# Start-up rework for the first sample: transpose banks, beta-add copies, split adapter-load semaphores and prologue order

A Trainium2 kernel in raw Bass, reviewed for correctness before it was run.

## The reference

~~~python
import numpy as np
import jax
import jax.numpy as jnp
def _softmax(x, axis=-1):
    return jax.nn.softmax(x, axis=axis)
def _gelu(x):
    return jax.nn.gelu(x, approximate=True)
def _silu(x):
    return jax.nn.silu(x)
def _sigmoid(x):
    return jax.nn.sigmoid(x)
def _layernorm(x, axis=-1, eps=1e-05):
    m = jnp.mean(x, axis=axis, keepdims=True)
    v = jnp.var(x, axis=axis, keepdims=True)
    return (x - m) / jnp.sqrt(v + eps)
def _scatter_add(tgt, idx, src, axis=0):
    return tgt.at[idx].add(src)
def _segment_sum(src, seg, n):
    return jax.ops.segment_sum(src, seg, n)
kernel_name = 'mk_cond_resid_d2_seqx_r2_25264b'
def setup_inputs(seed: int=0):
    np.random.seed(seed)
    _w = jnp.asarray
    def _rec_inputs():
        import jax
        import jax.numpy as jnp
        _rk = jax.random.key(seed)
        x = -7.109e-05 + 0.9999 * jax.random.normal(jax.random.fold_in(_rk, 1), (32, 512, 512), jnp.float32)
        _lenS = 512 - jax.random.randint(jax.random.fold_in(_rk, 7), (32,), 0, max(1, 512 // 4) + 1, jnp.int32)
        _lenS2 = 512 - jax.random.randint(jax.random.fold_in(_rk, 8), (32,), 0, max(1, 512 // 4) + 1, jnp.int32)
        itok_B_0_8 = jax.random.randint(jax.random.fold_in(_rk, 11), (32,), 0, 9, jnp.int32)
        itok_B_0_30 = jax.random.randint(jax.random.fold_in(_rk, 12), (32,), 0, 31, jnp.int32)
        return (x, itok_B_0_8, itok_B_0_30)
    x, itok_B_0_8, itok_B_0_30 = _rec_inputs()
    def _L0_cond_setup():
        import jax, jax.numpy as jnp
        import numpy as np
        LN_EPS = 1e-05
        key = jax.random.key(seed)
        ks = jax.random.split(key, 8)
        B, S, H, A, L = (32, 1024, 512, 128, 10)
        return {'hidden_states': jax.random.normal(ks[0], (B, S, H), dtype=jnp.float32), 'language_ids': jax.random.randint(ks[1], (B,), 0, L, dtype=jnp.int64), 'W1': jax.random.normal(ks[2], (L, H, A), dtype=jnp.float32) * (1.0 / np.sqrt(H)), 'b1': jnp.zeros((L, A), dtype=jnp.float32), 'W2': jax.random.normal(ks[3], (L, A, H), dtype=jnp.float32) * (1.0 / np.sqrt(A)), 'b2': jnp.zeros((L, H), dtype=jnp.float32), 'gamma': jnp.ones((L, H), dtype=jnp.float32), 'beta': jnp.zeros((L, H), dtype=jnp.float32)}
    _L0_cond_all = _L0_cond_setup()
    _L0_cond_in = {k: v for k, v in _L0_cond_all.items() if k in ('W1', 'b1', 'W2', 'b2', 'gamma', 'beta')}
    del _L0_cond_all
    def _L1_cond_setup():
        import jax, jax.numpy as jnp
        import numpy as np
        C, I, O = (32, 512, 512)
        B, T = (64, 256)
        key = jax.random.key(seed)
        kx, kc, kw, kb = jax.random.split(key, 4)
        x = jax.random.normal(kx, (B, T, I), dtype=jnp.float32)
        cat_ids = jax.random.randint(kc, (B,), 0, C)
        W = 0.02 * jax.random.normal(kw, (C, I, O), dtype=jnp.float32)
        b = jnp.zeros((C, O), dtype=jnp.float32)
        return {'x': x, 'cat_ids': cat_ids, 'W': W, 'b': b}
    _L1_cond_all = _L1_cond_setup()
    _L1_cond_in = {k: v for k, v in _L1_cond_all.items() if k in ('W', 'b')}
    del _L1_cond_all
    return {'x': x, 'itok_B_0_8': itok_B_0_8, 'itok_B_0_30': itok_B_0_30, 'L0_cond_W1': _L0_cond_in['W1'], 'L0_cond_b1': _L0_cond_in['b1'], 'L0_cond_W2': _L0_cond_in['W2'], 'L0_cond_b2': _L0_cond_in['b2'], 'L0_cond_gamma': _L0_cond_in['gamma'], 'L0_cond_beta': _L0_cond_in['beta'], 'L1_cond_W': _L1_cond_in['W'], 'L1_cond_b': _L1_cond_in['b']}
def reference(x, itok_B_0_8, itok_B_0_30, L0_cond_W1, L0_cond_b1, L0_cond_W2, L0_cond_b2, L0_cond_gamma, L0_cond_beta, L1_cond_W, L1_cond_b):
    import jax
    import jax.numpy as jnp
    def _L0_cond_ref(hidden_states, language_ids, W1, b1, W2, b2, gamma, beta):
        import jax, jax.numpy as jnp
        import numpy as np
        LN_EPS = 1e-05
        w1 = W1[language_ids]
        w2 = W2[language_ids]
        h = jnp.einsum('bsh,bha->bsa', hidden_states, w1) + b1[language_ids][:, None, :]
        h = jax.nn.relu(h)
        adapted = jnp.einsum('bsa,bah->bsh', h, w2) + b2[language_ids][:, None, :]
        x = hidden_states + adapted
        mean = jnp.mean(x, axis=-1, keepdims=True)
        var = jnp.mean(jnp.square(x - mean), axis=-1, keepdims=True)
        normed = (x - mean) * jax.lax.rsqrt(var + LN_EPS)
        return normed * gamma[language_ids][:, None, :] + beta[language_ids][:, None, :]
    def _L1_cond_ref(x, cat_ids, W, b):
        import jax, jax.numpy as jnp
        import numpy as np
        C, I, O = (32, 512, 512)
        B, T = (64, 256)
        selected_W = W[cat_ids]
        selected_b = b[cat_ids]
        if x.ndim == 2:
            return jnp.einsum('bi,bio->bo', x, selected_W) + selected_b
        return jnp.einsum('bti,bio->bto', x, selected_W) + selected_b[:, None, :]
    x = x + _L0_cond_ref(x, itok_B_0_8, L0_cond_W1, L0_cond_b1, L0_cond_W2, L0_cond_b2, L0_cond_gamma, L0_cond_beta)
    x = x + _L1_cond_ref(x, itok_B_0_30, L1_cond_W, L1_cond_b)
    return x
_drawn_inputs = setup_inputs
def setup_inputs(seed=0):
    import zlib
    import numpy as np
    out = dict(_drawn_inputs(seed))
    spreads = {'L0_cond_b1': (0.0, 0.1),
     'L0_cond_b2': (0.0, 0.1),
     'L0_cond_gamma': (1.0, 0.2),
     'L0_cond_beta': (0.0, 0.1),
     'L1_cond_b': (0.0, 0.1)}
    factors = {}
    for name, (base, spread) in spreads.items():
        noise = np.random.default_rng([zlib.crc32(name.encode()), seed]).standard_normal(out[name].shape)
        drawn = base * np.exp(spread * noise) if base else spread * noise
        out[name] = jnp.asarray(drawn.astype(out[name].dtype))
    for name, factor in factors.items():
        out[name] = (out[name] * factor).astype(out[name].dtype)
    return out
~~~

## The kernel before

This version passed the check below.

~~~python
import concourse.bass as bass
from concourse import mybir
from contextlib import ExitStack
class Step:
    def __init__(self, h, p):
        self.h, self.p = h, p
    def next(self):
        return Step(self.h + (self.p + 1) // 2, (self.p + 1) % 2)
    def sample(self, back):
        return 2 * self.h + (self.p - back)
    def pairs(self, back):
        return self.h + (self.p - back) // 2
    def count(self, per, back, more):
        return (2 * per) * self.h + (per * (self.p - back) + more)
    def since(self, k):
        return 2 * self.h + self.p >= k if isinstance(self.h, int) else k <= 2
def adapter_then_conditional_linear(nc, x, lang_ids, cat_ids, W1, b1, W2, b2, gamma, beta, W, b, out):
    F32 = mybir.dt.float32
    F32R = mybir.dt.float32r
    I32 = mybir.dt.int32
    ALU = mybir.AluOpType
    ACT = mybir.ActivationFunctionType
    S, T, H = x.shape
    L, _, A = W1.shape
    G = W.shape[0]
    P = 128
    NT = T // P
    NC = H // P
    NP = 2 * NC + 1
    EPS = 1e-5
    assert A == P and NT == 4 and NC == 4 and S % 2 == 0
    x_rows = x.rearrange("s (p t) h -> s p t h", t=NT)
    out_rows = out.rearrange("s (p t) h -> s p t h", t=NT)
    w1_rows = W1.rearrange("l (c p) a -> l p c a", p=P)
    w_rows = W.rearrange("g (c p) o -> g p c o", p=P)
    ctx = ExitStack()
    with ctx:
        def sb(name, shape, dt=F32):
            return ctx.enter_context(nc.sbuf_tensor(name, shape, dt))
        def bank(name):
            return ctx.enter_context(nc.psum_tensor(name, [P, 512], F32))
        def sem(name):
            return ctx.enter_context(nc.semaphore(name))
        x_tok = [sb(f"x_tok{i}", [P, NT, H]) for i in range(2)]
        w1_raw = [sb(f"w1_raw{i}", [P, NC, A]) for i in range(2)]
        w2_raw = [sb(f"w2_raw{i}", [P, H]) for i in range(2)]
        w_raw = [sb(f"w_raw{i}", [P, NC, H]) for i in range(2)]
        b2_bc = [sb(f"b2_bc{i}", [P, H]) for i in range(2)]
        b_bc = [sb(f"b_bc{i}", [P, H]) for i in range(2)]
        params = [sb(f"params{i}", [P, NP]) for i in range(2)]
        xT_hi = sb("xT_hi", [P, NC, T], F32R)
        xT_lo = sb("xT_lo", [P, NC, T], F32R)
        xT_beta = [sb(f"xT_beta{i}", [P, NC, T]) for i in range(2)]
        w1_hi = [sb(f"w1_hi{i}", [P, NC, A], F32R) for i in range(2)]
        w1_lo = [sb(f"w1_lo{i}", [P, NC, A], F32R) for i in range(2)]
        w2_hi = [sb(f"w2_hi{i}", [P, H], F32R) for i in range(2)]
        w2_lo = [sb(f"w2_lo{i}", [P, H], F32R) for i in range(2)]
        hT_hi = sb("hT_hi", [P, T], F32R)
        hT_lo = sb("hT_lo", [P, T], F32R)
        y = sb("y", [P, NT, H])
        y_sum = sb("y_sum", [P, NT])
        neg_mean = sb("neg_mean", [P, NT])
        sq_sum = sb("sq_sum", [P, NT])
        std = sb("std", [P, NT])
        r0 = sb("r0", [P, NT])
        var_eps = sb("var_eps", [P, NT])
        newton = sb("newton", [P, NT])
        newton2 = sb("newton2", [P, NT])
        rstd = sb("rstd", [P, NT])
        neg_mean_rstd = sb("neg_mean_rstd", [P, NT])
        norm = sb("norm", [P, NT, H])
        x1T_hi = [sb(f"x1T_hi{i}", [P, NC, T], F32R) for i in range(2)]
        x1T_lo = [sb(f"x1T_lo{i}", [P, NC, T], F32R) for i in range(2)]
        w_hi = [sb(f"w_hi{i}", [P, NC, H], F32R) for i in range(2)]
        w_lo = [sb(f"w_lo{i}", [P, NC, H], F32R) for i in range(2)]
        out_half = [sb(f"out_half{i}", [P, NT // 2, H]) for i in range(2)]
        ident = sb("ident", [P, P])
        eps = sb("eps", [P, 1])
        zeros = sb("zeros", [P, P])
        spare = sb("spare", [P, 4])
        ids = sb("ids", [1, 2, S], I32)
        param_rows = sb("param_rows", [L * NP, P])
        param_table = sb("param_table", [P, L, NP])
        x_bank = [bank(f"x_bank{i}") for i in range(2)]
        n_bank = [bank(f"n_bank{i}") for i in range(2)]
        d_bank = [bank(f"d_bank{i}") for i in range(2)]
        o_bank = [bank(f"o_bank{i}") for i in range(2)]
        def norm_bank(k, c):
            return [*n_bank, *(n_bank if k.since(2) else o_bank)][c]
        def down_bank(k, t):
            return [d_bank[1], *(x_bank if k.since(1) else o_bank), d_bank[0]][t]
        lang_in = sem("lang_in")
        cat_in = sem("cat_in")
        rows_in = sem("rows_in")
        x0_left_in = sem("x0_left_in")
        x_in = [sem(f"x_in{i}") for i in range(2)]
        adapter_in = [sem(f"adapter_in{i}") for i in range(2)]
        params_in = [sem(f"params_in{i}") for i in range(2)]
        w_in = [sem(f"w_in{i}") for i in range(2)]
        b_in = [sem(f"b_in{i}") for i in range(2)]
        stored = [sem(f"stored{i}") for i in range(2)]
        table_turned = sem("table_turned")
        xT_done = sem("xT_done")
        up_done = sem("up_done")
        down_done = sem("down_done")
        nT_done = sem("nT_done")
        linear_done = sem("linear_done")
        w12_hi_done = sem("w12_hi_done")
        xT_copied = sem("xT_copied")
        norm_act_done = sem("norm_act_done")
        x1_hi_done = sem("x1_hi_done")
        w_hi_done = sem("w_hi_done")
        relu_done = sem("relu_done")
        h_hi_done = sem("h_hi_done")
        sq_done = sem("sq_done")
        std_done = sem("std_done")
        zeros_done = sem("zeros_done")
        first_w12_hi_done = sem("first_w12_hi_done")
        table_done = sem("table_done")
        xT_lo_done = sem("xT_lo_done")
        norm_dve_done = sem("norm_dve_done")
        x1_done = sem("x1_done")
        x1_lo_done = sem("x1_lo_done")
        h_lo_done = sem("h_lo_done")
        y_done = sem("y_done")
        mean_done = sem("mean_done")
        stat_done = sem("stat_done")
        rstd_only_done = sem("rstd_only_done")
        rstd_done = sem("rstd_done")
        out_done = sem("out_done")
        ident_done = sem("ident_done")
        w12_lo_done = sem("w12_lo_done")
        first_beta_done = sem("first_beta_done")
        diag_done = sem("diag_done")
        x_b2_done = sem("x_b2_done")
        w_lo_done = sem("w_lo_done")
        OUT_CREDIT = 2
        STORE_CREDIT = 16
        block = ctx.enter_context(nc.Block())
        @block.sync
        def _(sp):
            def sample_id(which, s, count):
                return sp.value_load(ids[0:1, which, bass.ds(s, 1)], min_val=0, max_val=count - 1)
            def load_x(s, p):
                sp.dma_start(x_tok[p][:, :, :], x_rows[bass.ds(s, 1)].rearrange("o p t h -> p (o t) h")
                             ).then_inc(x_in[p], 16)
            def load_adapter(lang, p):
                sp.dma_start(w1_raw[p][:, :, :], w1_rows[bass.ds(lang, 1)].rearrange("o p c a -> p (o c) a")
                             ).then_inc(adapter_in[p], 16)
                sp.dma_start(w2_raw[p][:, :], W2[bass.ds(lang, 1)].rearrange("o a h -> (o a) h")
                             ).then_inc(adapter_in[p], 16)
                sp.dma_start(b2_bc[p][:, :], b2[bass.ds(lang, 1)].to_broadcast([P, H])
                             ).then_inc(adapter_in[p], 16)
            def load_params(lang, p):
                sp.dma_start(params[p][:, :], param_table[:, bass.ds(lang, 1), :].rearrange("p o n -> p (o n)")
                             ).then_inc(params_in[p], 16)
            def load_w(g, p):
                sp.dma_start(w_raw[p][:, :, :], w_rows[bass.ds(g, 1)].rearrange("o p c h -> p (o c) h")
                             ).then_inc(w_in[p], 16)
            def load_b(g, p):
                sp.dma_start(b_bc[p][:, :], b[bass.ds(g, 1)].to_broadcast([P, H])).then_inc(b_in[p], 16)
            def store(k, back, half, lo=0, hi=2):
                sp.wait_ge(out_done, k.count(NT, back, 2 * half + hi + OUT_CREDIT))
                dst = out_rows[bass.ds(k.sample(back), 1)].rearrange("o p t h -> p (o t) h")
                sp.dma_start(dst[:, 2 * half + lo:2 * half + hi, :], out_half[half][:, lo:hi, :]
                             ).then_inc(stored[half], 16)
            def step(h, p, loads=True, w_load=True, turn=True, linear=True):
                k, q = Step(h, p), 1 - p
                if w_load:
                    cat_w = sample_id(1, k.sample(0), G)
                if turn:
                    cat_b = sample_id(1, k.sample(1), G)
                if loads:
                    lang = sample_id(0, k.sample(-1), L)
                    if k.since(1):
                        sp.wait_ge(y_done, k.count(NT, 0, 0))
                    load_x(k.sample(-1), q)
                    load_adapter(lang, q)
                if turn:
                    if k.since(2):
                        sp.wait_ge(out_done, k.count(NT, 2, OUT_CREDIT))
                    load_b(cat_b, q)
                if linear:
                    store(k, 2, 0)
                if loads:
                    if k.since(1):
                        sp.wait_ge(x1_done, k.count(NC, 0, 0))
                    load_params(lang, q)
                if w_load:
                    if k.since(2):
                        sp.wait_ge(w_lo_done, k.count(1, 1, 0))
                    load_w(cat_w, p)
                if linear:
                    store(k, 2, 1)
            sp.dma_start(ids[0:1, 0, :], lang_ids.rearrange("(o s) -> o s", o=1)).then_inc(lang_in, 16)
            left, right = slice(0, H // 2), slice(H // 2, H)
            sp.dma_start(x_tok[0][:, :, left], x_rows[0, :, :, left]).then_inc(x0_left_in, 16)
            for rows, at in ((gamma, 0), (beta, L * NC)):
                sp.dma_start(param_rows[at:at + L * NC, :], rows.rearrange("l (c p) -> (l c) p", p=P)
                             ).then_inc(rows_in, 16)
            sp.dma_start(param_rows[2 * L * NC:L * NP, :], b1).then_inc(rows_in, 16)
            sp.dma_start(x_tok[0][:, :, right], x_rows[0, :, :, right]).then_inc(x_in[0], 16)
            sp.dma_start(ids[0:1, 1, :], cat_ids.rearrange("(o s) -> o s", o=1)).then_inc(cat_in, 16)
            sp.wait_ge(lang_in, 16)
            lang0 = sample_id(0, 0, L)
            load_adapter(lang0, 0)
            sp.wait_ge(table_done, 3)
            load_params(lang0, 0)
            sp.wait_ge(cat_in, 16)
            step(0, 0, turn=False, linear=False)
            step(0, 1, linear=False)
            with sp.Fori(1, S // 2 - 1) as h:
                step(h, 0)
                step(h, 1)
            step(S // 2 - 1, 0)
            step(S // 2 - 1, 1, loads=False)
            step(S // 2, 0, loads=False, w_load=False)
            last = Step(S // 2, 1)
            store(last, 2, 0)
            store(last, 2, 1, 0, 1)
            store(last, 2, 1, 1, 2)
            sp.wait_ge(stored[0], 16 * S + STORE_CREDIT)
            sp.wait_ge(stored[1], 16 * (S + 1) + STORE_CREDIT)
        @block.gpsimd
        def _(pool):
            pool.memset(ident[:, :], 0.0).then_inc(ident_done, 1)
            pool.memset(eps[:, :], EPS).then_inc(ident_done, 1)
            pool.wait_ge(ident_done, 2)
            pool.affine_select(out=ident[:, :], in_=ident[:, :], compare_op=ALU.not_equal, fill=1.0,
                               base=0, pattern=[[-1, P]], channel_multiplier=1).then_inc(ident_done, 1)
            def split_w12(k, back, p, first=False):
                if first:
                    pool.wait_ge(first_w12_hi_done, 1)
                else:
                    pool.wait_ge(w12_hi_done, k.count(2, back, -1))
                pool.tensor_tensor(w1_lo[p][:, :, :], w1_raw[p][:, :, :], w1_hi[p][:, :, :].bitcast(F32),
                                   ALU.subtract).then_inc(w12_lo_done, 1)
                if first:
                    pool.wait_ge(first_w12_hi_done, 2)
                else:
                    pool.wait_ge(w12_hi_done, k.count(2, back, 0))
                pool.tensor_tensor(w2_lo[p][:, :], w2_raw[p][:, :], w2_hi[p][:, :].bitcast(F32),
                                   ALU.subtract).then_inc(w12_lo_done, 1)
            def step(h, p, adapter=True, turn=True, follow=True):
                k, q = Step(h, p), 1 - p
                if turn:
                    pool.wait_ge(w_in[q], 16 * k.pairs(1) + 16)
                    raw = w_raw[q][:, :, :]
                    blocks = bass.AP(raw.tensor, raw.offset, [[NC * H, P], [H + P, NC], [1, P]])
                    pool.tensor_tensor(blocks, blocks,
                                       ident[:, :].rearrange("p (o n) -> p o n", o=1).to_broadcast([P, NC, P]),
                                       ALU.add).then_inc(diag_done, 1)
                if adapter:
                    pool.wait_ge(xT_done, k.count(NC, 0, NC))
                    for t in range(NT):
                        pool.tensor_tensor(x_tok[p][:, t, :], x_tok[p][:, t, :], b2_bc[p][:, :],
                                           ALU.add).then_inc(x_b2_done, 1)
                if turn:
                    for c in range(NC):
                        pool.wait_ge(w_hi_done, k.count(NC, 1, c + 1))
                        ins = pool.tensor_tensor(w_lo[q][:, c, :], w_raw[q][:, c, :],
                                                 w_hi[q][:, c, :].bitcast(F32), ALU.subtract)
                    ins.then_inc(w_lo_done, 1)
                if follow:
                    split_w12(k, -1, q)
            pool.wait_ge(ident_done, 3)
            split_w12(Step(0, 0), 0, 0, first=True)
            step(0, 0, turn=False)
            step(0, 1)
            with pool.Fori(1, S // 2 - 1) as h:
                step(h, 0)
                step(h, 1)
            step(S // 2 - 1, 0)
            step(S // 2 - 1, 1, follow=False)
            step(S // 2, 0, adapter=False, follow=False)
        @block.scalar
        def _(act):
            def split_w12(k, back, p):
                act.wait_ge(adapter_in[p], 48 * k.pairs(back) + 48)
                if k.since(2 + back):
                    act.wait_ge(down_done, k.count(NT, back + 1, 0))
                act.activation(w1_hi[p][:, :, :], w1_raw[p][:, :, :], ACT.Copy).then_inc(w12_hi_done, 1)
                act.activation(w2_hi[p][:, :], w2_raw[p][:, :], ACT.Copy).then_inc(w12_hi_done, 1)
            def copy_xT(k, c):
                p = k.p
                act.wait_ge(xT_done, k.count(NC, 0, c + 1))
                act.activation(xT_hi[:, c, :], x_bank[c % 2][:, :], ACT.Copy)
                if not k.since(1):
                    act.activation(xT_beta[p][:, c, :], x_bank[c % 2][:, :], ACT.Copy).then_inc(xT_copied, 1)
                    return
                if c == 0:
                    act.wait_ge(params_in[p], 16 * k.pairs(0) + 16)
                if c == 0 and k.since(2):
                    act.wait_ge(x1_done, k.count(NC, 1, 0))
                act.activation(xT_beta[p][:, c, :], x_bank[c % 2][:, :], ACT.Identity,
                               bias=params[p][:, NC + c:NC + c + 1]).then_inc(xT_copied, 1)
            def split_w(k):
                q = 1 - k.p
                act.wait_ge(diag_done, k.count(1, 0, 0))
                for c in range(NC):
                    act.activation(w_hi[q][:, c, :], w_raw[q][:, c, :], ACT.Copy).then_inc(w_hi_done, 1)
            def relu(k):
                act.wait_ge(up_done, k.count(1, 0, 1))
                act.activation(d_bank[0][:, :], d_bank[0][:, :], ACT.Relu,
                               bias=params[k.p][:, 2 * NC:NP]).then_inc(relu_done, 1)
                act.wait_ge(relu_done, k.count(1, 0, 1))
                act.activation(hT_hi[:, :], d_bank[0][:, :], ACT.Copy).then_inc(h_hi_done, 1)
            def step(h, p, adapter=True, turn=True, follow=True):
                k, q = Step(h, p), 1 - p
                def normalise(t):
                    act.activation(norm[:, t, :], y[:, t, :], ACT.Identity, scale=rstd[:, t:t + 1],
                                   bias=neg_mean_rstd[:, t:t + 1]).then_inc(norm_act_done, 1)
                def x1_hi(c):
                    act.wait_ge(x1_done, k.count(NC, 1, c + 1))
                    act.activation(x1T_hi[q][:, c, :], norm_bank(k, c)[:, :], ACT.Copy).then_inc(x1_hi_done, 1)
                if adapter and k.since(2):
                    copy_xT(k, 0)
                    copy_xT(k, 1)
                if turn:
                    act.wait_ge(rstd_done, k.count(1, 0, 0))
                    if k.since(2):
                        act.wait_ge(nT_done, k.count(NC, 1, 0))
                    normalise(0)
                    normalise(1)
                if adapter and k.since(2):
                    copy_xT(k, 2)
                    copy_xT(k, 3)
                if turn and not k.since(2):
                    split_w(k)
                if adapter and not k.since(2):
                    relu(k)
                if not k.since(1):
                    copy_xT(k.next(), 0)
                    copy_xT(k.next(), 1)
                if turn:
                    if k.since(2):
                        split_w(k)
                    x1_hi(0)
                    x1_hi(1)
                if adapter and k.since(2):
                    relu(k)
                if turn:
                    x1_hi(2)
                    x1_hi(3)
                if follow:
                    split_w12(k, -1, q)
                if adapter:
                    for t in range(NT):
                        act.wait_ge(y_done, k.count(NT, 0, t + 1))
                        if t % 2 == 0:
                            act.wait_ge(mean_done, k.count(2, 0, t // 2 + 1))
                        act.activation(norm[:, t, :], y[:, t, :], ACT.Square, bias=neg_mean[:, t:t + 1],
                                       accum_out=sq_sum[:, t:t + 1]).then_inc(sq_done, 1)
                    act.wait_ge(sq_done, k.count(NT, 0, NT))
                    act.activation(std[:, :], sq_sum[:, :], ACT.Sqrt, scale=1.0 / H,
                                   bias=eps[:, 0:1]).then_inc(std_done, 1)
                if not k.since(1):
                    copy_xT(k.next(), 2)
                    copy_xT(k.next(), 3)
            act.wait_ge(ident_done, 2)
            act.activation(spare[:, 3:4], eps[:, :], ACT.Sqrt)
            for c in range(NC):
                copy_xT(Step(0, 0), c)
            act.wait_ge(params_in[0], 16)
            act.wait_ge(xT_copied, NC)
            for c in range(NC):
                act.activation(xT_beta[0][:, c, :], xT_beta[0][:, c, :], ACT.Identity,
                               bias=params[0][:, NC + c:NC + c + 1]).then_inc(first_beta_done, 1)
            step(0, 0, turn=False)
            step(0, 1)
            with act.Fori(1, S // 2 - 1) as h:
                step(h, 0)
                step(h, 1)
            step(S // 2 - 1, 0)
            step(S // 2 - 1, 1, follow=False)
            step(S // 2, 0, adapter=False, follow=False)
        @block.vector
        def _(dve):
            STATS = 4
            dve.memset(zeros[:, :], 0.0).then_inc(zeros_done, 1)
            dve.memset(spare[:, 0:1], 0.0).then_inc(out_done, OUT_CREDIT)
            for half in range(2):
                dve.memset(spare[:, 1 + half:2 + half], 0.0).then_inc(stored[half], STORE_CREDIT)
            dve.wait_ge(table_turned, 1)
            turned = n_bank[0]
            for at, n, lo in ((0, NC, 0), (L * NC, NC, NC), (2 * L * NC, 1, 2 * NC)):
                dve.tensor_copy(param_table[:, :, lo:lo + n],
                                turned[:, at:at + L * n].rearrange("p (l n) -> p l n", n=n)
                                ).then_inc(table_done, 1)
            def xT_low(k, c):
                dve.wait_ge(xT_copied, k.count(NC, 0, c + 1))
                dve.tensor_tensor(xT_lo[:, c, :], x_bank[c % 2][:, :], xT_hi[:, c, :].bitcast(F32),
                                  ALU.subtract).then_inc(xT_lo_done, 1)
            def h_low(k):
                dve.wait_ge(h_hi_done, k.count(1, 0, 1))
                dve.tensor_tensor(hT_lo[:, :], d_bank[0][:, :], hT_hi[:, :].bitcast(F32),
                                  ALU.subtract).then_inc(h_lo_done, 1)
            def step(h, p, adapter=True, turn=True, linear=True):
                k, q = Step(h, p), 1 - p
                def normalise(t):
                    dve.tensor_scalar(norm[:, t, :], y[:, t, :], rstd[:, t:t + 1], neg_mean_rstd[:, t:t + 1],
                                      ALU.mult, ALU.add).then_inc(norm_dve_done, 1)
                def output(t):
                    dve.wait_ge(linear_done, k.count(NT, 2, t + 1))
                    if t == 0:
                        dve.wait_ge(b_in[p], 16 * k.pairs(2) + 16)
                    if t % 2 == 0:
                        dve.wait_ge(stored[t // 2], k.count(16, 2, STORE_CREDIT))
                    dve.tensor_tensor(out_half[t // 2][:, t % 2, :], o_bank[t % 2][:, :], b_bc[p][:, :],
                                      ALU.add).then_inc(out_done, 1)
                def x1(c):
                    dve.wait_ge(nT_done, k.count(NC, 1, c + 1))
                    if not k.since(2):
                        dve.wait_ge(first_beta_done, c + 1)
                    dve.scalar_tensor_tensor(norm_bank(k, c)[:, :], norm_bank(k, c)[:, :], params[q][:, c:c + 1],
                                             xT_beta[q][:, c, :], ALU.mult, ALU.add).then_inc(x1_done, 1)
                def x1_low(c):
                    dve.wait_ge(x1_hi_done, k.count(NC, 1, c + 1))
                    dve.tensor_tensor(x1T_lo[q][:, c, :], norm_bank(k, c)[:, :], x1T_hi[q][:, c, :].bitcast(F32),
                                      ALU.subtract).then_inc(x1_lo_done, 1)
                def y_tile(t):
                    dve.wait_ge(down_done, k.count(NT, 0, t + 1))
                    dve.wait_ge(x_b2_done, k.count(NT, 0, t + 1))
                    dve.scalar_tensor_tensor(y[:, t, :], down_bank(k, t)[:, :], 1.0, x_tok[p][:, t, :],
                                             ALU.mult, ALU.add, accum_out=y_sum[:, t:t + 1]
                                             ).then_inc(y_done, 1)
                def mean(i):
                    dve.wait_ge(y_done, k.count(NT, 0, 2 * i + 2))
                    dve.tensor_scalar(neg_mean[:, 2 * i:2 * i + 2], y_sum[:, 2 * i:2 * i + 2], -1.0 / H, None,
                                      ALU.mult).then_inc(mean_done, 1)
                if adapter and k.since(2):
                    xT_low(k, 0)
                    xT_low(k, 1)
                if turn:
                    normalise(2)
                    normalise(3)
                if linear:
                    output(0)
                if adapter and k.since(2):
                    xT_low(k, 2)
                    xT_low(k, 3)
                if adapter and not k.since(1):
                    h_low(k)
                if turn and not k.since(2):
                    x1(0)
                    h_low(k)
                    x1(1)
                    x1(2)
                    x1(3)
                    y_tile(0)
                    y_tile(1)
                    mean(0)
                    x1_low(0)
                    x1_low(1)
                    y_tile(2)
                    y_tile(3)
                    mean(1)
                    x1_low(2)
                    x1_low(3)
                if linear:
                    output(1)
                if turn and k.since(2):
                    x1(0)
                    x1(1)
                    x1_low(0)
                    x1_low(1)
                if turn and k.since(2):
                    x1(2)
                if adapter and k.since(2):
                    h_low(k)
                if turn and k.since(2):
                    x1(3)
                    x1_low(2)
                if adapter and not (turn and not k.since(2)):
                    if k.since(1):
                        dve.wait_ge(norm_act_done, k.count(2, 0, 0))
                    y_tile(0)
                    y_tile(1)
                    mean(0)
                    if not k.since(1):
                        xT_low(k.next(), 0)
                        xT_low(k.next(), 1)
                    y_tile(2)
                    y_tile(3)
                    mean(1)
                if turn and k.since(2):
                    x1_low(3)
                if linear:
                    output(2)
                if adapter:
                    dve.wait_ge(sq_done, k.count(NT, 0, NT))
                    dve.tensor_scalar(var_eps[:, :], sq_sum[:, :], 1.0 / H, EPS, ALU.mult, ALU.add
                                      ).then_inc(stat_done, 1)
                if linear:
                    output(3)
                if adapter:
                    dve.wait_ge(std_done, k.count(1, 0, 1))
                    dve.reciprocal(r0[:, :], std[:, :]).then_inc(stat_done, 1)
                    dve.wait_ge(stat_done, k.count(STATS, 0, 2))
                    dve.scalar_tensor_tensor(newton[:, :], r0[:, :], -0.5, var_eps[:, :], ALU.mult, ALU.mult
                                             ).then_inc(stat_done, 1)
                    dve.wait_ge(stat_done, k.count(STATS, 0, 3))
                    dve.tensor_tensor(newton2[:, :], newton[:, :], r0[:, :], ALU.mult).then_inc(stat_done, 1)
                    dve.wait_ge(stat_done, k.count(STATS, 0, 4))
                    dve.scalar_tensor_tensor(rstd[:, :], newton2[:, :], 1.5, r0[:, :], ALU.add, ALU.mult
                                             ).then_inc(rstd_only_done, 1)
                    dve.wait_ge(rstd_only_done, k.count(1, 0, 1))
                    dve.tensor_tensor(neg_mean_rstd[:, :], neg_mean[:, :], rstd[:, :], ALU.mult
                                      ).then_inc(rstd_done, 1)
                    dve.wait_ge(rstd_done, k.count(1, 0, 1))
                if not k.since(1):
                    xT_low(k.next(), 2)
                    xT_low(k.next(), 3)
            xT_low(Step(0, 0), 0)
            dve.wait_ge(adapter_in[0], 48)
            dve.tensor_copy(w1_hi[0][:, :, :], w1_raw[0][:, :, :]).then_inc(first_w12_hi_done, 1)
            for c in range(1, NC):
                xT_low(Step(0, 0), c)
            dve.tensor_copy(w2_hi[0][:, :], w2_raw[0][:, :]).then_inc(first_w12_hi_done, 1)
            step(0, 0, turn=False, linear=False)
            step(0, 1, linear=False)
            with dve.Fori(1, S // 2) as h:
                step(h, 0)
                step(h, 1)
            step(S // 2, 0, adapter=False)
            step(S // 2, 1, adapter=False, turn=False)
        @block.tensor
        def _(pe):
            def split_product(acc, lhs_hi, lhs_lo, rhs_hi, rhs_lo, first, last):
                pe.matmul(acc, lhs_hi, rhs_hi, start=first, stop=False)
                pe.matmul(acc, lhs_hi, rhs_lo, start=False, stop=False)
                return pe.matmul(acc, lhs_lo, rhs_hi, start=False, stop=last)
            def keep_clock(count):
                for _ in range(count):
                    pe.matmul(n_bank[1][:, 0:P], zeros[:, :], zeros[:, :], start=True, stop=True)
            def turn_x(k, c):
                if c == 0 and not k.since(1):
                    pe.wait_ge(x0_left_in, 16)
                if c == (0 if k.since(1) else NC // 2):
                    pe.wait_ge(x_in[k.p], 16 * k.pairs(0) + 16)
                if c >= 2:
                    pe.wait_ge(xT_lo_done, k.count(NC, 0, c - 1))
                elif k.since(2):
                    pe.wait_ge(y_done, k.count(NT, 1, c + 2))
                for t in range(NT):
                    ins = pe.transpose(x_bank[c % 2][:, t * P:(t + 1) * P],
                                       x_tok[k.p][:, t, c * P:(c + 1) * P], ident[:, :])
                ins.then_inc(xT_done, 1)
            def step(h, p, adapter=True, turn=True, linear=True):
                k, q = Step(h, p), 1 - p
                first = not k.since(1)
                def turn_norm(c):
                    if c == 0:
                        pe.wait_ge(norm_act_done, k.count(2, 0, 0))
                        pe.wait_ge(norm_dve_done, k.count(2, 0, 0))
                    if k.since(2):
                        pe.wait_ge(x1_lo_done, k.count(NC, 1, c - 1))
                    for t in range(NT):
                        ins = pe.transpose(norm_bank(k, c)[:, t * P:(t + 1) * P],
                                           norm[:, t, c * P:(c + 1) * P], ident[:, :])
                    ins.then_inc(nT_done, 1)
                def up():
                    pe.wait_ge(xT_lo_done, k.count(NC, 0, NC))
                    pe.wait_ge(w12_lo_done, k.count(2, 0, 1))
                    if not first:
                        pe.wait_ge(y_done, k.count(NT, 0, 0))
                    for c in range(NC):
                        ins = split_product(d_bank[0][:, :], w1_hi[p][:, c, :], w1_lo[p][:, c, :],
                                            xT_hi[:, c, :], xT_lo[:, c, :], c == 0, c == NC - 1)
                    ins.then_inc(up_done, 1)
                def down(t):
                    if t == 0:
                        pe.wait_ge(h_lo_done, k.count(1, 0, 1))
                        pe.wait_ge(w12_lo_done, k.count(2, 0, 2))
                    tokens = slice(t * P, (t + 1) * P)
                    split_product(down_bank(k, t)[:, :], hT_hi[:, tokens], hT_lo[:, tokens],
                                  w2_hi[p][:, :], w2_lo[p][:, :], True, True).then_inc(down_done, 1)
                def linear_tile(t):
                    if t == 0:
                        pe.wait_ge(x1_lo_done, k.count(NC, 2, NC))
                        pe.wait_ge(w_lo_done, k.count(1, 1, 0))
                    pe.wait_ge(out_done, k.count(NT, 2, t - 1 + OUT_CREDIT))
                    tokens = slice(t * P, (t + 1) * P)
                    for c in range(NC):
                        ins = split_product(o_bank[t % 2][:, :], x1T_hi[p][:, c, tokens], x1T_lo[p][:, c, tokens],
                                            w_hi[p][:, c, :], w_lo[p][:, c, :], c == 0, c == NC - 1)
                    ins.then_inc(linear_done, 1)
                if adapter and k.since(2):
                    turn_x(k, 0)
                    turn_x(k, 1)
                if linear:
                    linear_tile(0)
                if adapter and k.since(2):
                    turn_x(k, 2)
                    turn_x(k, 3)
                if adapter and not k.since(2):
                    up()
                if linear:
                    linear_tile(1)
                if turn:
                    turn_norm(0)
                    turn_norm(1)
                if first:
                    turn_x(k.next(), 0)
                    turn_x(k.next(), 1)
                    keep_clock(5)
                if adapter and k.since(2):
                    up()
                if turn:
                    turn_norm(2)
                    turn_norm(3)
                if adapter and not k.since(2):
                    for t in range(NT):
                        down(t)
                if linear:
                    linear_tile(2)
                if adapter and k.since(2):
                    for t in range(NT):
                        down(t)
                if first:
                    turn_x(k.next(), 2)
                    turn_x(k.next(), 3)
                    keep_clock(24)
                if linear:
                    linear_tile(3)
            pe.wait_ge(zeros_done, 1)
            keep_clock(9)
            pe.wait_ge(ident_done, 3)
            turn_x(Step(0, 0), 0)
            turn_x(Step(0, 0), 1)
            pe.wait_ge(rows_in, 48)
            pe.transpose(n_bank[0][:, 0:L * NP], param_rows[:, :], ident[0:L * NP, 0:L * NP]
                         ).then_inc(table_turned, 1)
            keep_clock(6)
            turn_x(Step(0, 0), 2)
            keep_clock(4)
            turn_x(Step(0, 0), 3)
            keep_clock(5)
            pe.wait_ge(table_done, 3)
            step(0, 0, turn=False, linear=False)
            step(0, 1, linear=False)
            with pe.Fori(1, S // 2) as h:
                step(h, 0)
                step(h, 1)
            step(S // 2, 0, adapter=False)
            step(S // 2, 1, adapter=False, turn=False)
_INS = ["x", "itok_B_0_8", "itok_B_0_30", "L0_cond_W1", "L0_cond_b1", "L0_cond_W2", "L0_cond_b2",
        "L0_cond_gamma", "L0_cond_beta", "L1_cond_W", "L1_cond_b"]
def kernel(**inputs):
    import numpy as _np
    import concourse.bacc as _bacc
    from concourse import mybir as _mybir
    from concourse.bass_utils import run_bass_kernel_spmd as _run
    nc = _bacc.Bacc("TRN2", target_bir_lowering=False, num_devices=1)
    arrays, args = {}, []
    for name in _INS:
        a = _np.ascontiguousarray(inputs[name])
        arrays[f"in_{name}"] = a
        args.append(nc.dram_tensor(f"in_{name}", a.shape, _mybir.dt.from_np(a.dtype), kind="ExternalInput").ap())
    shape = inputs["x"].shape
    args.append(nc.dram_tensor("out", shape, _mybir.dt.float32, kind="ExternalOutput").ap())
    adapter_then_conditional_linear(nc, *args)
    r = _run(nc, [arrays], core_ids=[0])
    return r.results[0]["out"]
~~~

## The change

The change shortens the time before the first adapter matmul. Sample 0's four transposed blocks each get their own PSUM bank, `x_bank` for blocks 0 and 1 and the still idle `o_bank` for 2 and 3, so the tensor engine need not wait for evacuation. The scalar engine first makes the four `xT_hi` copies and signals `first_xT_hi_done`. It then forms `xT_beta` straight from PSUM with the beta bias, which removes the in-place second pass. W1, W2 and b2 get separate arrival semaphores, so each consumer waits only for what it reads.

~~~diff
--- before.py
+++ after.py
@@ -84,8 +84,10 @@
         x_bank = [bank(f"x_bank{i}") for i in range(2)]
         n_bank = [bank(f"n_bank{i}") for i in range(2)]
         d_bank = [bank(f"d_bank{i}") for i in range(2)]
         o_bank = [bank(f"o_bank{i}") for i in range(2)]
+        def xT_bank(k, c):
+            return [*x_bank, *(x_bank if k.since(1) else o_bank)][c]
         def norm_bank(k, c):
             return [*n_bank, *(n_bank if k.since(2) else o_bank)][c]
         def down_bank(k, t):
             return [d_bank[1], *(x_bank if k.since(1) else o_bank), d_bank[0]][t]
@@ -93,9 +95,11 @@
         cat_in = sem("cat_in")
         rows_in = sem("rows_in")
         x0_left_in = sem("x0_left_in")
         x_in = [sem(f"x_in{i}") for i in range(2)]
-        adapter_in = [sem(f"adapter_in{i}") for i in range(2)]
+        w1_in = [sem(f"w1_in{i}") for i in range(2)]
+        w2_in = [sem(f"w2_in{i}") for i in range(2)]
+        b2_in = [sem(f"b2_in{i}") for i in range(2)]
         params_in = [sem(f"params_in{i}") for i in range(2)]
         w_in = [sem(f"w_in{i}") for i in range(2)]
         b_in = [sem(f"b_in{i}") for i in range(2)]
         stored = [sem(f"stored{i}") for i in range(2)]
@@ -105,8 +109,9 @@
         down_done = sem("down_done")
         nT_done = sem("nT_done")
         linear_done = sem("linear_done")
         w12_hi_done = sem("w12_hi_done")
+        first_xT_hi_done = sem("first_xT_hi_done")
         xT_copied = sem("xT_copied")
         norm_act_done = sem("norm_act_done")
         x1_hi_done = sem("x1_hi_done")
         w_hi_done = sem("w_hi_done")
@@ -129,9 +134,8 @@
         rstd_done = sem("rstd_done")
         out_done = sem("out_done")
         ident_done = sem("ident_done")
         w12_lo_done = sem("w12_lo_done")
-        first_beta_done = sem("first_beta_done")
         diag_done = sem("diag_done")
         x_b2_done = sem("x_b2_done")
         w_lo_done = sem("w_lo_done")
         OUT_CREDIT = 2
@@ -143,15 +147,16 @@
                 return sp.value_load(ids[0:1, which, bass.ds(s, 1)], min_val=0, max_val=count - 1)
             def load_x(s, p):
                 sp.dma_start(x_tok[p][:, :, :], x_rows[bass.ds(s, 1)].rearrange("o p t h -> p (o t) h")
                              ).then_inc(x_in[p], 16)
-            def load_adapter(lang, p):
+            def load_w12(lang, p):
                 sp.dma_start(w1_raw[p][:, :, :], w1_rows[bass.ds(lang, 1)].rearrange("o p c a -> p (o c) a")
-                             ).then_inc(adapter_in[p], 16)
+                             ).then_inc(w1_in[p], 16)
                 sp.dma_start(w2_raw[p][:, :], W2[bass.ds(lang, 1)].rearrange("o a h -> (o a) h")
-                             ).then_inc(adapter_in[p], 16)
+                             ).then_inc(w2_in[p], 16)
+            def load_b2(lang, p):
                 sp.dma_start(b2_bc[p][:, :], b2[bass.ds(lang, 1)].to_broadcast([P, H])
-                             ).then_inc(adapter_in[p], 16)
+                             ).then_inc(b2_in[p], 16)
             def load_params(lang, p):
                 sp.dma_start(params[p][:, :], param_table[:, bass.ds(lang, 1), :].rearrange("p o n -> p (o n)")
                              ).then_inc(params_in[p], 16)
             def load_w(g, p):
@@ -174,9 +179,10 @@
                     lang = sample_id(0, k.sample(-1), L)
                     if k.since(1):
                         sp.wait_ge(y_done, k.count(NT, 0, 0))
                     load_x(k.sample(-1), q)
-                    load_adapter(lang, q)
+                    load_w12(lang, q)
+                    load_b2(lang, q)
                 if turn:
                     if k.since(2):
                         sp.wait_ge(out_done, k.count(NT, 2, OUT_CREDIT))
                     load_b(cat_b, q)
@@ -202,11 +208,12 @@
             sp.dma_start(x_tok[0][:, :, right], x_rows[0, :, :, right]).then_inc(x_in[0], 16)
             sp.dma_start(ids[0:1, 1, :], cat_ids.rearrange("(o s) -> o s", o=1)).then_inc(cat_in, 16)
             sp.wait_ge(lang_in, 16)
             lang0 = sample_id(0, 0, L)
-            load_adapter(lang0, 0)
+            load_w12(lang0, 0)
             sp.wait_ge(table_done, 3)
             load_params(lang0, 0)
+            load_b2(lang0, 0)
             sp.wait_ge(cat_in, 16)
             step(0, 0, turn=False, linear=False)
             step(0, 1, linear=False)
             with sp.Fori(1, S // 2 - 1) as h:
@@ -251,8 +258,9 @@
                                        ident[:, :].rearrange("p (o n) -> p o n", o=1).to_broadcast([P, NC, P]),
                                        ALU.add).then_inc(diag_done, 1)
                 if adapter:
                     pool.wait_ge(xT_done, k.count(NC, 0, NC))
+                    pool.wait_ge(b2_in[p], 16 * k.pairs(0) + 16)
                     for t in range(NT):
                         pool.tensor_tensor(x_tok[p][:, t, :], x_tok[p][:, t, :], b2_bc[p][:, :],
                                            ALU.add).then_inc(x_b2_done, 1)
                 if turn:
@@ -275,25 +283,24 @@
             step(S // 2, 0, adapter=False, follow=False)
         @block.scalar
         def _(act):
             def split_w12(k, back, p):
-                act.wait_ge(adapter_in[p], 48 * k.pairs(back) + 48)
+                act.wait_ge(w1_in[p], 16 * k.pairs(back) + 16)
                 if k.since(2 + back):
                     act.wait_ge(down_done, k.count(NT, back + 1, 0))
                 act.activation(w1_hi[p][:, :, :], w1_raw[p][:, :, :], ACT.Copy).then_inc(w12_hi_done, 1)
+                act.wait_ge(w2_in[p], 16 * k.pairs(back) + 16)
                 act.activation(w2_hi[p][:, :], w2_raw[p][:, :], ACT.Copy).then_inc(w12_hi_done, 1)
             def copy_xT(k, c):
                 p = k.p
-                act.wait_ge(xT_done, k.count(NC, 0, c + 1))
-                act.activation(xT_hi[:, c, :], x_bank[c % 2][:, :], ACT.Copy)
-                if not k.since(1):
-                    act.activation(xT_beta[p][:, c, :], x_bank[c % 2][:, :], ACT.Copy).then_inc(xT_copied, 1)
-                    return
+                if k.since(1):
+                    act.wait_ge(xT_done, k.count(NC, 0, c + 1))
+                    act.activation(xT_hi[:, c, :], x_bank[c % 2][:, :], ACT.Copy)
                 if c == 0:
                     act.wait_ge(params_in[p], 16 * k.pairs(0) + 16)
                 if c == 0 and k.since(2):
                     act.wait_ge(x1_done, k.count(NC, 1, 0))
-                act.activation(xT_beta[p][:, c, :], x_bank[c % 2][:, :], ACT.Identity,
+                act.activation(xT_beta[p][:, c, :], xT_bank(k, c)[:, :], ACT.Identity,
                                bias=params[p][:, NC + c:NC + c + 1]).then_inc(xT_copied, 1)
             def split_w(k):
                 q = 1 - k.p
                 act.wait_ge(diag_done, k.count(1, 0, 0))
@@ -359,14 +366,12 @@
                     copy_xT(k.next(), 3)
             act.wait_ge(ident_done, 2)
             act.activation(spare[:, 3:4], eps[:, :], ACT.Sqrt)
             for c in range(NC):
+                act.wait_ge(xT_done, c + 1)
+                act.activation(xT_hi[:, c, :], xT_bank(Step(0, 0), c)[:, :], ACT.Copy).then_inc(first_xT_hi_done, 1)
+            for c in range(NC):
                 copy_xT(Step(0, 0), c)
-            act.wait_ge(params_in[0], 16)
-            act.wait_ge(xT_copied, NC)
-            for c in range(NC):
-                act.activation(xT_beta[0][:, c, :], xT_beta[0][:, c, :], ACT.Identity,
-                               bias=params[0][:, NC + c:NC + c + 1]).then_inc(first_beta_done, 1)
             step(0, 0, turn=False)
             step(0, 1)
             with act.Fori(1, S // 2 - 1) as h:
                 step(h, 0)
@@ -387,10 +392,13 @@
                 dve.tensor_copy(param_table[:, :, lo:lo + n],
                                 turned[:, at:at + L * n].rearrange("p (l n) -> p l n", n=n)
                                 ).then_inc(table_done, 1)
             def xT_low(k, c):
-                dve.wait_ge(xT_copied, k.count(NC, 0, c + 1))
-                dve.tensor_tensor(xT_lo[:, c, :], x_bank[c % 2][:, :], xT_hi[:, c, :].bitcast(F32),
+                if k.since(1):
+                    dve.wait_ge(xT_copied, k.count(NC, 0, c + 1))
+                else:
+                    dve.wait_ge(first_xT_hi_done, c + 1)
+                dve.tensor_tensor(xT_lo[:, c, :], xT_bank(k, c)[:, :], xT_hi[:, c, :].bitcast(F32),
                                   ALU.subtract).then_inc(xT_lo_done, 1)
             def h_low(k):
                 dve.wait_ge(h_hi_done, k.count(1, 0, 1))
                 dve.tensor_tensor(hT_lo[:, :], d_bank[0][:, :], hT_hi[:, :].bitcast(F32),
@@ -409,10 +417,8 @@
                     dve.tensor_tensor(out_half[t // 2][:, t % 2, :], o_bank[t % 2][:, :], b_bc[p][:, :],
                                       ALU.add).then_inc(out_done, 1)
                 def x1(c):
                     dve.wait_ge(nT_done, k.count(NC, 1, c + 1))
-                    if not k.since(2):
-                        dve.wait_ge(first_beta_done, c + 1)
                     dve.scalar_tensor_tensor(norm_bank(k, c)[:, :], norm_bank(k, c)[:, :], params[q][:, c:c + 1],
                                              xT_beta[q][:, c, :], ALU.mult, ALU.add).then_inc(x1_done, 1)
                 def x1_low(c):
                     dve.wait_ge(x1_hi_done, k.count(NC, 1, c + 1))
@@ -511,12 +517,14 @@
                 if not k.since(1):
                     xT_low(k.next(), 2)
                     xT_low(k.next(), 3)
             xT_low(Step(0, 0), 0)
-            dve.wait_ge(adapter_in[0], 48)
+            xT_low(Step(0, 0), 1)
+            dve.wait_ge(w1_in[0], 16)
             dve.tensor_copy(w1_hi[0][:, :, :], w1_raw[0][:, :, :]).then_inc(first_w12_hi_done, 1)
-            for c in range(1, NC):
-                xT_low(Step(0, 0), c)
+            xT_low(Step(0, 0), 2)
+            xT_low(Step(0, 0), 3)
+            dve.wait_ge(w2_in[0], 16)
             dve.tensor_copy(w2_hi[0][:, :], w2_raw[0][:, :]).then_inc(first_w12_hi_done, 1)
             step(0, 0, turn=False, linear=False)
             step(0, 1, linear=False)
             with dve.Fori(1, S // 2) as h:
@@ -537,14 +545,16 @@
                 if c == 0 and not k.since(1):
                     pe.wait_ge(x0_left_in, 16)
                 if c == (0 if k.since(1) else NC // 2):
                     pe.wait_ge(x_in[k.p], 16 * k.pairs(0) + 16)
-                if c >= 2:
+                if c >= 2 and k.since(1):
                     pe.wait_ge(xT_lo_done, k.count(NC, 0, c - 1))
+                elif c == 0 and k.since(1) and not k.since(2):
+                    pe.wait_ge(xT_copied, NC)
                 elif k.since(2):
                     pe.wait_ge(y_done, k.count(NT, 1, c + 2))
                 for t in range(NT):
-                    ins = pe.transpose(x_bank[c % 2][:, t * P:(t + 1) * P],
+                    ins = pe.transpose(xT_bank(k, c)[:, t * P:(t + 1) * P],
                                        x_tok[k.p][:, t, c * P:(c + 1) * P], ident[:, :])
                 ins.then_inc(xT_done, 1)
             def step(h, p, adapter=True, turn=True, linear=True):
                 k, q = Step(h, p), 1 - p
@@ -626,15 +636,14 @@
             pe.wait_ge(zeros_done, 1)
             keep_clock(9)
             pe.wait_ge(ident_done, 3)
             turn_x(Step(0, 0), 0)
-            turn_x(Step(0, 0), 1)
             pe.wait_ge(rows_in, 48)
             pe.transpose(n_bank[0][:, 0:L * NP], param_rows[:, :], ident[0:L * NP, 0:L * NP]
                          ).then_inc(table_turned, 1)
+            turn_x(Step(0, 0), 1)
             keep_clock(6)
             turn_x(Step(0, 0), 2)
-            keep_clock(4)
             turn_x(Step(0, 0), 3)
             keep_clock(5)
             pe.wait_ge(table_done, 3)
             step(0, 0, turn=False, linear=False)
~~~

## The check

The check is the build for the chip, then a run in the instruction-level simulator with its race detector on. The run must end, and the outputs must be finite and agree with the reference within bounds. The ways it can end:

A. it passes
B. a data race: two accesses to the same memory (SBUF, PSUM or DRAM) that nothing orders, a PSUM bank conflict among them
C. a semaphore race: a wait that different increments can meet, or an increment or clear that is not ordered with a wait and can change what the wait sees
D. deadlock or hang: instructions wait on each other for ever, whether the build finds the cycle, the simulator stops, or the run times out
E. NaN or inf turns up in an output or on the way
F. wrong values: finite, but they differ from the reference by more than the check allows
G. a read of memory that was never written or still holds another tile's data, or an access out of bounds
H. the build refuses the kernel: no space, an operand or instruction that the hardware rules do not allow, or a check of the builder such as low-precision accumulation
I. the chip stops the program with an error

## The review, before the run

**Sample 0's transpose banks: concurrent readers (least trusted).**
- Before, vector `xT_low` waited on `xT_copied`, which fires after both scalar reads of that bank. For sample 0 it now waits on `dve.wait_ge(first_xT_hi_done, c + 1)`, which covers only the `xT_hi` read.
- The second scalar read, `act.activation(xT_beta[p][:, c, :], xT_bank(k, c)[:, :], ACT.Identity, ...)`, comes after `params_in[0] >= 16`. That traces back to `table_done >= 3`, which the vector engine increments before `xT_low(Step(0, 0), 0)`.
- The scalar engine never waits on `xT_lo_done`, and the vector engine does not wait on `xT_copied` here. For each c in 0..3, the two reads of one bank on all 128 partitions are therefore unordered.
- Blocks 2 and 3 are the most exposed. The vector engine stops at `dve.wait_ge(w1_in[0], 16)` and copies W1 before reading `o_bank`, while the scalar engine may already be making its beta copies.
- The bytes are only read, so values cannot change by the usual race rule. The Trainium skill, "PSUM — Partial Sum Buffer", counts a ScalarE read against a VectorE read of one bank and quadrant as a collision. Every other PSUM hand-over in this kernel is ordered by a semaphore.

**PSUM reuse by the tensor engine: safe.**
- `turn_x(Step(0,1), 0)` rewrites `x_bank[0]`. `up()` has already waited for `xT_lo_done >= 4`, and the new `pe.wait_ge(xT_copied, NC)` covers the beta reads. Block 1 follows in program order.
- `turn_x(Step(0,1), 2)` waits for `xT_lo_done >= 5`, which implies `xT_copied >= 5`.
- `down(1)` and `down(2)` of sample 0 overwrite `o_bank`. They wait for `h_lo_done >= 1`, which follows `h_hi_done`, which the scalar engine raises after all four beta copies. The vector reads precede `h_low` in program order.
- `turn_norm(2)` and `turn_norm(3)` come after the y reads through the statistics chain.

**Removed `first_beta_done`: safe.** `x1` reads `xT_beta[0]` after `nT_done`. That needs `norm_act_done >= 2`, raised by the scalar engine after the beta copies. `params[0]` is covered by the same chain.

**Counts: safe.**
- `xT_copied` and `xT_lo_done` still gain 4 per sample, and `first_xT_hi_done` reaches 4.
- `w1_in[p]`, `w2_in[p]` and `b2_in[p]` gain 16 per sample of that parity. `16 * k.pairs(-1) + 16` gives 16 for sample 1 and 32 for sample 2.
- The Pool wait `16 * k.pairs(0) + 16` equals 16h + 16 in the loop.
- The next load on each semaphore sits behind `y_done` of the previous sample of that parity. Earlier increments have therefore been waited for, and no two loads in flight share one count.

**b2, W1 and W2 data: safe.** Sample 0's b2 arrives after `table_done`, and Pool now waits for it explicitly before the in-place add. Pool's first low split follows `first_w12_hi_done`, which the vector engine raises after `w1_in[0]` and `w2_in[0]`.

**Deadlock: none found.** The table transpose needs only block 0 and `rows_in`. Sample 0's `turn_x` depends on no evacuation. The scalar wait for `params_in[0]` depends on the vector table copies and the SP load, neither of which needs the beta copies. `xT_copied >= 4` therefore arrives.

**Layouts and numerics: safe.** The bank count stays at eight, and shapes and dtypes are unchanged. Beta is added to the same fp32 value as before. In the loop, `since(1)` and `since(2)` hold, so `xT_bank` gives the old mapping.

The one point no line closes is the pair of unordered reads in sample 0's banks. Whether the check rejects read against read is uncertain, but nothing in the code orders them.

A 0.40, B 0.54, C 0.01, D 0.02, E 0.005, F 0.01, G 0.005, H 0.005, I 0.005

Forecast: B

## The result

The version failed with a data race.

~~~text
PsumBankConflict: PSUM bank conflict (core 0): Activation READ(x_bank0) and the earlier DVE READ(x_bank0) both use PSUM bank 0, partitions 0-31, and nothing orders them: the earlier instruction is DVE instruction #8 and engine Activation is only synchronized with DVE instructions through #7. Two engines may not access one 2048-byte PSUM bank within the same 32-partition quadrant at the same time, reads included and whether or not their bytes overlap (here partitions 0-127 on DVE and 0-127 on Activation): the bank is one single-ported RAM per partition and the hardware does not arbitrate. On trn2 the NEFF runs to completion and NRT reports TRAINIUM_NC_ERROR_TYPE_PSUM_COLLISION (NRT_EXEC_COMPLETED_WITH_ERR, code 1004), a colliding read can return corrupted data and a colliding Activation or DVE write is mostly dropped; measured for every pairing of a PE write, an Activation read or write and a DVE read or write in one block, clean across quadrants and across banks. Order the two with a semaphore wait, or put them on different banks. (neuron-cc's scheduler fences such pairs, in a pass concourse does not run; Tile serializes the accesses to each PSUM bank.)
Prior Instruction I-1072 : DVE TensorTensor wait:S[first_xT_hi_done]>=1 out=[dt.float32r@xT_lo_set:[[2048, 128], [1, 512]]] in=[dt.float32@x_bank0_set:[[512, 128], [1, 512]], dt.float32@xT_hi_set:[[2048, 128], [1, 512]]] op=AluOpType.subtract  update:S[xT_lo_done]++1
Current Instruction I-708 : ACT Activation wait:S[params_in0]>=16 out=[dt.float32@xT_beta0_set:[[2048, 128], [1, 512]]] in=[dt.float32@x_bank0_set:[[512, 128], [1, 512]], dt.float32@params0_set+4:[[9, 128], [1, 1]], 1, 0] func=ActivationFunctionType.Identity  update:S[xT_copied]++1
~~~

## The repair

A later version passed the same check. Against the failing version:

~~~diff
--- before.py
+++ after.py
@@ -295,6 +295,8 @@
                 if k.since(1):
                     act.wait_ge(xT_done, k.count(NC, 0, c + 1))
                     act.activation(xT_hi[:, c, :], x_bank[c % 2][:, :], ACT.Copy)
+                else:
+                    act.wait_ge(xT_lo_done, c + 1)
                 if c == 0:
                     act.wait_ge(params_in[p], 16 * k.pairs(0) + 16)
                 if c == 0 and k.since(2):
~~~

## Why

The fault lies in sample 0's prologue, where the scalar and vector engines both read the transposed block in PSUM. Each block c has three evacuating reads: the scalar `xT_hi` copy, the vector `xT_low` subtract and the scalar `xT_beta` copy.

**Before the change.** For sample 0, `copy_xT` made both scalar reads and only then incremented `xT_copied`. `xT_low` waited on `xT_copied`, so the vector read came after both scalar reads.

**After the change.** The first scalar loop makes the `xT_hi` copies and increments `first_xT_hi_done`. `xT_low` for sample 0 now waits only on that: `dve.wait_ge(first_xT_hi_done, c + 1)`. The second scalar read became a separate, later instruction, `act.activation(xT_beta[p][:, c, :], xT_bank(k, c)[:, :], ACT.Identity, ...)`. For sample 0 its only cross-engine wait is `params_in[p]` at 16, on c = 0. Nothing on the scalar side waits for `xT_lo_done`, and nothing on the vector side waits for `xT_copied`, before those reads.

**How the message's numbers come about.** The vector stream starts with four memsets (`zeros`, `spare` for `out_done`, two for `stored`) and three `param_table` copies, which makes seven. The eighth is `xT_low(Step(0, 0), 0)`, whose printed wait is `S[first_xT_hi_done]>=1`. The scalar instruction has the wait `S[params_in0]>=16` and the bias `params0_set+4`, which is column `NC + c` with c = 0, so it is `copy_xT(Step(0, 0), 0)`.

The third table copy raises `table_done` to 3. The sync engine then issues `load_params(lang0, 0)`, which raises `params_in[0]`. That chain carries the scalar engine's knowledge of the vector engine up to instruction #7. Instruction #8 follows #7, and nothing carries its completion to the scalar engine before the beta copy, so the two reads of `x_bank[0]` on partitions 0-127 are unordered. The tool stopped at this pair. By the code, blocks 1, 2 and 3 have the same gap in `x_bank[1]` and `o_bank`; no run shows them being reported.

**The repair.** It adds one branch in `copy_xT`: `else: act.wait_ge(xT_lo_done, c + 1)`. `since(1)` is false only for sample 0, so it acts on exactly these four reads. `xT_low` increments `xT_lo_done` once per block in the order 0, 1, 2, 3, so the value c + 1 means that the vector read of block c has completed. The order in each bank becomes scalar `xT_hi`, vector `xT_low`, scalar `xT_beta`. This is a true completion order, so it cures the conflict rather than hiding it, and the later version passed.

No cycle follows from it. All four `xT_hi` copies precede the first beta copy on the scalar engine. The vector engine's `w1_in[0]` wait is met by a load that the sync engine issues before it waits on `table_done`.

These parts of the change did not cause the fault and stay in the passing version: `w1_in`, `w2_in` and `b2_in`, the move of `load_b2`, the Pool wait on b2, the removal of `first_beta_done`, the tensor engine's reordering and its wait `pe.wait_ge(xT_copied, NC)`. That last wait protects the later overwrite of `x_bank[0]` and, by program order, of `x_bank[1]`; it does not order the two readers.

The evidence does not settle whether the reads overlapped in simulated time, nor how much of the intended time saving the repair keeps. The beta copies of blocks 2 and 3 now also wait behind the vector engine's W1 copy.

## On a chip

It can do harm: the Trainium skill, "PSUM — Partial Sum Buffer", reports ScalarE-read against VectorE-read on one bank and quadrant raising `PSUM_COLLISION` (status 1004), with colliding readers mostly getting wrong data. That requires the two reads to overlap in time. The code leaves this open for all four blocks, and no chip run of this kernel is shown.

## The review in hindsight

The review forecast B and named the mechanism that the tool reported. The deciding step was comparing what the old and new semaphores cover: "For sample 0 it now waits on `dve.wait_ge(first_xT_hi_done, c + 1)`, which covers only the `xT_hi` read." It then traced the scalar engine's `params_in[0]` wait back to the vector engine's table copies. That is the "through #7" in the message, and it stops one instruction short of `xT_low(Step(0, 0), 0)`.

It called blocks 2 and 3 "the most exposed". That concerns likely overlap in time; the tool checks order alone and stopped at block 0, which the review had included with "For each c in 0..3".

A weakness is confidence. It kept 0.40 on a pass because "Whether the check rejects read against read is uncertain", although it had already found that no edge existed and that the skill page counts such a pair as a collision.

## What to carry to other kernels

When a change splits one completion signal into an earlier and a later one, list every access that the old signal covered and find a new edge for each that the earlier signal no longer covers. In PSUM do this for reads against reads too: ScalarE and VectorE reading one bank in the same quadrant must be ordered, even if nobody writes. When following a wait chain back to another engine, note the last instruction of that engine which it proves finished, since the next one in that queue is not covered.
